# A change to a kernel

A Trainium2 kernel in raw Bass. Each change is traced through the code before it is run; then its result is given, and at the end why.

## The inputs

From the reference program:

~~~python
kernel_name = 'mk_vit_tower_cls_d1_tok_img768_r4_6aee12'
~~~

The reference program's inputs, by name, type and shape:

~~~text
x: float32 [64, 3, 224, 224]
cls_tok: float32 [1, 1, 192]
L0_tok_ln1_g: float32 [768]
L0_tok_ln1_b: float32 [768]
L0_tok_W_proj: float32 [768, 192]
L0_tok_b_proj: float32 [192]
L0_tok_ln2_g: float32 [192]
L0_tok_ln2_b: float32 [192]
L0_tok_pos_embedding: float32 [1, 197, 192]
L0_tok_cls_token: float32 [1, 1, 192]
L0_attn_qkv_w: float32 [2304, 192]
L0_attn_proj_w: float32 [192, 768]
L0_attn_proj_b: float32 [192]
L0_attn_tab_kv: float32 [30, 64]
L0_attn_tab_kh: float32 [30, 64]
L0_attn_tab_vv: float32 [30, 64]
L0_attn_tab_vh: float32 [30, 64]
L0_ffn_w_fc_sh: float32 [192, 192]
L0_ffn_w_proj_sh: float32 [192, 192]
L0_ffn_w1: float32 [8, 192, 192]
L0_ffn_w2: float32 [8, 192, 192]
L0_ffn_router_w: float32 [8, 192]
L0_ffn_balance_bias: float32 [8]
~~~

## The kernel

This version passes the check below. Parts that the changes do not touch are left out, as marked.

~~~python
import numpy as np
import concourse.bass as bass
from concourse import mybir
from contextlib import ExitStack
fp32 = mybir.dt.float32
ALU = mybir.AluOpType
ACT = mybir.ActivationFunctionType
AX = mybir.AxisListType
B, CH, IMG, PATCH = 64, 3, 224, 16
SIDE = IMG // PATCH
NTOK = SIDE * SIDE + 2
DIM = 192
PDIM = PATCH * PATCH * CH
HEADS, HD = 12, 64
PAIRS = HEADS // 2
EXPERTS = 8
EPS = 1e-5
SCALE = HD ** -0.5
GB = 8
GROUPS = B // GB
GT = GB * NTOK
HALF = NTOK // 2
TILES = 2 * GB
PRIMED = 1
C0, C1 = 128, DIM - 128
class Steps:
    def __init__(self, eng, sem, base=0):
        self.eng, self.sem, self.base, self.n = eng, sem, base, 0
    def did(self, ins):
        ins.then_inc(self.sem, 1)
        self.n += 1
    def settle(self):
        self.eng.wait_ge(self.sem, self.base + self.n)
    def settle_apart(self, passed):
        self.settle()
        self.eng.sem_inc(passed, 1)
class Memory:
    def __init__(self, nc, ctx, stage):
        self.nc, self.ctx, self.stage = nc, ctx, stage
    def sb(self, name, shape, dt=fp32):
        return self.ctx.enter_context(self.nc.sbuf_tensor(f"{self.stage}_{name}", shape, dt))
    def bank(self, name):
        return self.ctx.enter_context(self.nc.psum_tensor(f"{self.stage}_{name}", [128, 512], fp32))
    def sem(self, name):
        return self.ctx.enter_context(self.nc.semaphore(f"{self.stage}_{name}"))
def view(ap, dims, offset=0):
    return bass.AP(tensor=ap.tensor, offset=ap.offset + offset, ap=[list(ap.ap[0])] + [list(d) for d in dims])
def make_identity(pool, nc, ident, sem):
    nc.gpsimd.memset(ident[:, :], 0.0).then_inc(sem, 1)
    pool.wait_ge(sem, 1)
    nc.gpsimd.affine_select(out=ident[:, :], in_=ident[:, :], compare_op=ALU.not_equal, fill=1.0, base=0,
                            pattern=[[-1, 128]], channel_multiplier=1).then_inc(sem, 1)
def tokens_stage(nc, x, cls_tok, ln1_g, ln1_b, w_proj, b_proj, ln2_g, ln2_b, pos, cls_token, hidden0):
    P = GB * SIDE
    KC = PDIM // 128
    XROW = PATCH * IMG
    with ExitStack() as ctx:
        m = Memory(nc, ctx, "tok")
        pixels = m.sb("pixels", [P, 2, CH, XROW])
        normed = m.sb("normed", [P, 2, PDIM])
        patchT = m.sb("patchT", [128, 2, KC, P])
        w = m.sb("w", [128, 2, CH, DIM])
        g1, b1 = m.sb("g1", [128, 2, CH]), m.sb("b1", [128, 2, CH])
        b1x = m.sb("b1x", [128, KC, P])
# ... lines 65 to 77 stand in the diff
        ident = m.sb("ident", [128, 128])
        t_bank = [[m.bank(f"t{v}{i}") for i in range(2)] for v in range(2)]
        y_bank = [m.bank(f"y{v}") for v in range(2)]
        pixels_in = [m.sem(f"pixels_in{s}") for s in range(2)]
# ... lines 82 to 99 stand in the diff
                        sp.dma_start(pixels[SIDE * j:SIDE * (j + 1), s, :, :],
# ... lines 101 to 107 stand in the diff
                load(0, 0)
                load(1, 1)
                with sp.Fori(0, (GROUPS - 2) // 2) as pair:
                    gg = pair * 2
                    for s in range(2):
# ... lines 113 to 118 stand in the diff
                    sp.wait_ge(rows_out[s], 16 * GB * (GROUPS // 2) + PRIMED)
# ... lines 120 to 141 stand in the diff
                pool.dma_start(w[:, :, :, :], w_proj.rearrange("(h q c) d -> q h c d", q=128, c=CH)).then_inc(consts_in, 16)
                for dst, src in ((g1, ln1_g), (b1, ln1_b)):
                    pool.dma_start(dst[:, :, :], src.rearrange("(h q c) -> q h c", q=128, c=CH)).then_inc(consts_in, 16)
                for dst, src in ((bias, b_proj), (g2, ln2_g), (b2, ln2_b)):
                    pool.dma_start(dst[:, :], bass.AP(tensor=src.tensor, offset=src.offset, ap=[[0, P], [1, DIM]])
                                   ).then_inc(consts_in, 16)
                for j in range(GB):
                    pool.dma_start(posb[SIDE * j:SIDE * (j + 1), :, :],
                                   pos[0, 1:SIDE * SIDE + 1, :].rearrange("(r w) d -> r w d", w=SIDE)).then_inc(consts_in, 16)
                for dst, src in ((cls[:, 0, :], cls_tok[0, 0, :]), (cls[:, 1, :], cls_token[0, 0, :]), (clsp[:, :], pos[0, 0, :])):
                    pool.dma_start(dst, bass.AP(tensor=src.tensor, offset=src.offset, ap=[[0, B], [1, DIM]])
                                   ).then_inc(consts_in, 16)
                pool.wait_ge(consts_in, 16 * CONSTS)
                nc.gpsimd.tensor_tensor(cls[:, 1, :], cls[:, 1, :], clsp[:, :], ALU.add).then_inc(cls_made, 1)
                nc.gpsimd.tensor_tensor(posb[:, :, :], posb[:, :, :],
                                        view(b2[:, :], [[0, SIDE], [1, DIM]]), ALU.add).then_inc(posb_made, 1)
                pool.wait_ge(cls_made, 1)
                pool.dma_start(hidden0[:, 0:2, :], cls[:, :, :]).then_inc(cls_out, 16)
                pool.wait_ge(posb_made, 1)
                with pool.Fori(0, GROUPS // 2) as pair:
# ... lines 162 to 175 stand in the diff
                dve.wait_ge(consts_in, 16 * CONSTS)
                nc.vector.memset(eps[:, :], EPS)
                for k in range(KC):
                    ins = nc.vector.tensor_copy(b1x[:, k, :], b1[:, k % 2, k // 2:k // 2 + 1].broadcast_to([128, P]))
                ins.then_inc(b1x_made, 1)
                dve.wait_ge(bias_full, 1)
                nc.vector.tensor_tensor(bias[:, :], y_bank[0][0:P, 0:DIM], bias[:, :], ALU.add)
                for k in range(KC):
# ... lines 184 to 235 stand in the diff
                for k in range(KC):
                    ins = nc.tensor.matmul(y_bank[0][0:P, 0:DIM], b1x[:, k, :], w[:, k % 2, k // 2, :], start=(k == 0), stop=(k == KC - 1))
                ins.then_inc(bias_full, 1)
                pe.wait_ge(w_scaled, 1)
                pe.wait_ge(ident_made, 2)
                def turn(wv, t, g):
                    v = wv % 2
                    pe.wait_ge(normed_made, t + 1)
                    if wv >= 2:
                        pe.wait_ge(patchT_made, t - 1 + PRIMED)
                    else:
                        pe.wait_ge(patchT_made, g * SIDE + PRIMED)
                    for k in range(KC):
                        ins = nc.tensor.transpose(t_bank[v][k // 3][:, (k % 3) * P:(k % 3 + 1) * P],
                                                  normed[:, v, 128 * k:128 * (k + 1)], ident[0:P, 0:P])
                    ins.then_inc(turned, 1)
                def project(wv, t, g):
# ... lines 253 to 261 stand in the diff
                    ins.then_inc(projected, 1)
                with pe.Fori(0, GROUPS) as g:
                    for wv in range(SIDE + 1):
                        if wv < SIDE:
                            turn(wv, g * SIDE + wv, g)
                        if wv:
                            project(wv - 1, g * SIDE + wv - 1, g)
def attention_stage(nc, hidden0, qkv_w, proj_w, proj_b, tab_kv, tab_kh, tab_vv, tab_vh, hidden1):
    ROWS = 30
    EXT = 32
    NG = 30
    CLSG = 15
    HC = 396
    UNIT = TILES
    STEPS = PAIRS * UNIT
    TURN, FIRST, LAST = 8, 20, 16
    with ExitStack() as ctx:
        m = Memory(nc, ctx, "att")
        hid = m.sb("hid", [HALF, TILES, DIM])
        resid = m.sb("resid", [HALF, TILES, DIM])
        norm = m.sb("norm", [HALF, 4, DIM])
        xT0, xT1 = m.sb("xT0", [C0, GT]), m.sb("xT1", [C1, GT])
        wT0, wT1 = m.sb("wT0", [C0, 3, PAIRS, 128]), m.sb("wT1", [C1, 3, PAIRS, 128])
        pw = m.sb("pw", [128, PAIRS, DIM])
        pbias = m.sb("pbias", [HALF, DIM])
        raw = m.sb("raw", [128, 2, 256])
        q2 = m.sb("q2", [128, GT])
        qx, kx = m.sb("qx", [128, 2, 2, GT]), m.sb("kx", [128, 2, 2, GT])
        vx = m.sb("vx", [HALF, 2, TILES, 160])
        oT = m.sb("oT", [128, 2, GT])
        rx = m.sb("rx", [96, 2, GT])
        tq = m.sb("tq", [128, NG, 64])
        tv = m.sb("tv", [96, NG, 128])
        tabT = m.sb("tabT", [128, 2, ROWS])
        onehot = m.sb("onehot", [EXT, 1 + 15 * SIDE])
        rowhot = m.sb("rowhot", [EXT, 1 + 15 * SIDE])
        ident = m.sb("ident", [128, 128])
        prob = m.sb("prob", [HALF, 2, 2, NTOK])
        probT = m.sb("probT", [HALF, 2, 2 * NTOK])
        npeak, total = m.sb("npeak", [HALF, 2, 2]), m.sb("total", [HALF, 2, 2])
        stat, mv, sd = m.sb("stat", [HALF, TILES, 6]), m.sb("mv", [HALF, TILES, 2]), m.sb("sd", [HALF, TILES, 1])
        eps = m.sb("eps", [128, 1])
        p_bank = [m.bank(f"p{i}") for i in range(2)]
        s_bank = [m.bank(f"s{i}") for i in range(2)]
        t_bank = [m.bank(f"t{i}") for i in range(2)]
        o_bank = [m.bank(f"o{i}") for i in range(2)]
        mv_made, sd_made = m.sem("mv_made"), m.sem("sd_made")
        consts_in, onehot_made, zeroed = m.sem("consts_in"), m.sem("onehot_made"), m.sem("zeroed")
        tables_in, tables_made, raw_in = m.sem("tables_in"), m.sem("tables_made"), [m.sem(f"raw_in{i}") for i in range(2)]
        hid_in, resid_made = m.sem("hid_in"), m.sem("resid_made")
        norm_made, dve_step, passed = m.sem("norm_made"), m.sem("dve_step"), m.sem("passed")
        full = [m.sem(f"full{i}") for i in range(2)]
        free = [m.sem(f"free{i}") for i in range(2)]
        prep_full, prep_free = m.sem("prep_full"), m.sem("prep_free")
        scores, peaks, exps, probs, turned, probT_made, outs, outs_used = (
            m.sem("scores"), m.sem("peaks"), m.sem("exps"), m.sem("probs"), m.sem("turned"), m.sem("probT_made"),
            m.sem("outs"), m.sem("outs_used"))
        hidden_out = m.sem("hidden_out")
        h0_tiles = hidden0.rearrange("b (h p) d -> p (b h) d", p=HALF)
        h1_tiles = hidden1.rearrange("b (h p) d -> p (b h) d", p=HALF)
        QROWS = 3 * HEADS * HD
        def q_cols(a):
            if a < CLSG:
                row = 14 - a
                return 1 + SIDE * row, (SIDE if row < SIDE else 1), 1
            if a == CLSG:
                return 0, 1, 1
            return 1 + (13 - (a - 16)), SIDE, SIDE
        def group_rhs(src, a):
            off, n, step = q_cols(a)
            return view(src, [[NTOK, GB], [step, n]], off)
        ROWBANKS = [[(CLSG, 0)] + [(14 - r, 1 + SIDE * r) for r in range(4)],
                    [(14 - r, SIDE * (r - 4)) for r in range(4, 8)],
                    [(14 - r, SIDE * (r - 8)) for r in range(8, 12)],
                    [(14 - r, SIDE * (r - 12)) for r in range(12, 15)]]
        ROWSPAN = [(0, 57), (57, 56), (113, 56), (169, 29)]
        COLBANKS = [range(0, 4), range(4, 8), range(8, 12), range(12, 14)]
        def prep_jobs():
            return [("qkv", t) for t in range(QROWS // 128)] + [("proj", p) for p in range(PAIRS)]
        def first_jobs(p):
# ... lines 342 to 357 left out
        with nc.Block() as block:
            @block.sync
            def _(sp):
                for s in (hidden_out, *free):
                    sp.sem_inc(s, PRIMED)
                sp.dma_start(hid[:, :, :], h0_tiles[:, 0:TILES, :]).then_inc(hid_in, 16)
                with sp.Fori(0, GROUPS) as g:
                    sp.wait_ge(norm_made, (g + 1) * TURN)
                    sp.wait_ge(resid_made, g + 1)
                    sp.dma_start(hid[:, :, :], h0_tiles[:, bass.ds(((g + 1) % GROUPS) * TILES, TILES), :]).then_inc(hid_in, 16)
                    for bank in range(2):
                        sp.wait_ge(free[bank], (g + 1) * G_JOBS + PRIMED)
                    sp.dma_start(h1_tiles[:, bass.ds(g * TILES, TILES), :], resid[:, :, :]).then_inc(hidden_out, 16)
                sp.wait_ge(hid_in, 16 * (GROUPS + 1))
                sp.wait_ge(hidden_out, 16 * GROUPS + PRIMED)
            @block.gpsimd
            def _(pool):
# ... lines 375 to 382 left out
                for n, (dst, pattern, base, mult, op, fill) in enumerate((
# ... lines 384 to 389 left out
                    nc.gpsimd.affine_select(out=dst, in_=dst, compare_op=op, fill=fill, base=base, pattern=pattern,
                                            channel_multiplier=mult).then_inc(onehot_made, 1)
                pool.wait_ge(onehot_made, 8)
                nc.gpsimd.tensor_tensor(onehot[:, :], onehot[:, :], rowhot[:, :], ALU.add).then_inc(onehot_made, 1)
# ... lines 394 to 417 left out
                with pool.Fori(0, GROUPS) as g:
                    pool.wait_ge(hid_in, g * 16 + 16)
                    pool.wait_ge(hidden_out, g * 16 + PRIMED)
                    nc.gpsimd.tensor_tensor(resid[:, :, :], hid[:, :, :], view(pbias[:, :], [[0, TILES], [1, DIM]]),
                                            ALU.add).then_inc(resid_made, 1)
            @block.scalar
            def _(act):
# ... lines 425 to 435 left out
                nc.scalar.activation(sd[:, :, :], mv[:, :, 1:2], ACT.Sqrt, bias=eps[0:HALF, :]).then_inc(sd_made, 1)
                with act.Fori(0, GROUPS) as g:
                    base = g * G_JOBS
                    def job(kind, p, j):
# ... lines 440 to 448 left out
                        elif j < 4:
                            cols = slice(j * HC, (j + 1) * HC)
                            nc.scalar.activation(q2[:, cols], bank[:, 0:HC], ACT.Copy, scale=SCALE)
                            nc.scalar.activation(qx[0:64, s, 0, cols], bank[0:64, 0:HC], ACT.Copy, scale=SCALE)
                            ins = nc.scalar.activation(qx[64:128, s, 1, cols], bank[64:128, 0:HC], ACT.Copy, scale=SCALE)
# ... lines 454 to 457 left out
                        elif j < 12:
                            first, n = ROWSPAN[j - 8]
                            for src, lo, head in ((32, 64, 0), (0, 32, 1)):
                                ins = nc.scalar.activation(view(qx[lo:lo + 32, s, head, :], [[NTOK, GB], [1, n]], first),
                                                           view(bank[src:src + 32, :], [[n, GB], [1, n]]), ACT.Copy)
                        else:
                            ins = nc.scalar.activation(
                                view(vx[:, s, 4 * (j - 16):4 * (j - 15), :], [[160, 4], [96, 2], [1, HD]]),
                                view(bank[0:HALF, :], [[128, 4], [HD, 2], [1, HD]]), ACT.Copy)
# ... lines 467 to 469 left out
                    for i in range(STEPS + 2):
                        n = g * STEPS + i
                        if i < STEPS:
                            act.wait_ge(peaks, n + 1)
                            if i >= 2:
                                act.wait_ge(turned, n - 1)
                            for h in range(2):
                                ins = nc.scalar.activation(prob[:, i % 2, h, :], s_bank[i % 2][0:HALF, h * NTOK:(h + 1) * NTOK],
                                                           ACT.Exp, bias=npeak[:, i % 2, h:h + 1],
# ... lines 479 to 482 left out
                        if i >= 2:
                            act.wait_ge(turned, n - 2 + 1)
# ... lines 485 to 489 left out
                    nc.scalar.activation(sd[:, :, :], mv[:, :, 1:2], ACT.Sqrt, bias=eps[0:HALF, :]).then_inc(sd_made, 1)
            @block.vector
            def _(dve):
                nc.vector.memset(eps[:, :], EPS)
                dve.wait_ge(consts_in, 16 * 5)
                dve.wait_ge(zeroed, 1)
                for lo, at in ((0, 32), (64, 0)):
                    src = tabT[lo:lo + 64, :, :]
                    def table(a, na, col, n, which, first, cstep, astep):
                        nc.vector.tensor_copy(tq[lo:lo + 64, a:a + na, at + col:at + col + n],
                                              view(src, [[astep, na], [cstep, n]], which * ROWS + first))
# ... lines 501 to 509 left out
                for s in range(2):
                    for lo, head in ((64, 0), (32, 1)):
                        ins = nc.vector.tensor_copy(view(kx[lo:lo + 32, s, head, :], [[NTOK, GB], [1, NTOK]]),
                                                    view(onehot[:, :], [[0, GB], [1, NTOK]]))
# ... lines 514 to 522 left out
                for h in range(2):
                    dve.wait_ge(prep_full, 1 + h + len(prep_jobs()))
                    for s in range(2):
                        ins = nc.vector.tensor_copy(view(vx[:, s, h:h + 1, 64:96], [[2 * 160, GB], [1, EXT]]),
                                                    view(s_bank[h][0:HALF, 0:EXT], [[0, GB], [1, EXT]]))
                ins.then_inc(tables_made, 1)
                PER_GROUP = 1 + STEPS + TILES
                st = Steps(dve, dve_step, 0)
                dve.wait_ge(hid_in, 16)
                for t in range(TILES):
                    ins = nc.vector.bn_stats(stat[:, t, :], hid[:, t, :])
                st.did(ins)
                st.settle_apart(passed)
                for t in range(TILES):
                    ins = nc.vector.bn_aggr(mv[:, t, :], stat[:, t, :])
                ins.then_inc(mv_made, 1)
                with dve.Fori(0, GROUPS) as g:
                    st = Steps(dve, dve_step, 1 + g * PER_GROUP)
                    base = g * G_JOBS
                    dve.wait_ge(sd_made, g + 1)
                    st.did(nc.vector.reciprocal(sd[:, :, :], sd[:, :, :]))
                    st.settle()
                    for j in range(TURN):
                        if j >= 2:
                            dve.wait_ge(full[j % 2], base + j // 2)
                        for t in (2 * j, 2 * j + 1):
                            ins = nc.vector.tensor_scalar(norm[:, t % 4, :], hid[:, t, :], mv[:, t, 0:1], sd[:, t, :],
                                                          ALU.subtract, ALU.mult)
                        ins.then_inc(norm_made, 1)
                    def job(kind, p, j):
                        k, s = order[kind, p, j], p % 2
                        bank, up_to = p_bank[k % 2], base + k // 2 + 1
                        if kind == "first" and 12 <= j < 16:
# ... lines 556 to 561 left out
                            for src, lo, head in ((32, 64, 0), (0, 32, 1)):
                                dst = view(qx[lo:lo + 32, s, head, :], [[NTOK, GB], [SIDE, SIDE], [1, n]], 1 + span[0])
                                ins = nc.vector.tensor_tensor(
                                    dst, view(bank[src:src + 32, :], [[n * SIDE, GB], [1, SIDE], [SIDE, n]]), dst, ALU.add)
                        elif kind == "last" and j < 4:
# ... lines 567 to 570 left out
                            dst = view(oT[:, s, :], [[NTOK, GB], [1, n]], first)
                            ins = nc.vector.tensor_tensor(dst, view(bank[:, :], [[n, GB], [1, n]]), dst, ALU.add)
                        elif kind == "last" and j < 8:
# ... lines 574 to 579 left out
                            dst = view(oT[:, s, :], [[NTOK, GB], [SIDE, SIDE], [1, n]], 1 + span[0])
                            ins = nc.vector.tensor_tensor(
                                dst, view(bank[:, :], [[n * SIDE, GB], [1, SIDE], [SIDE, n]]), dst, ALU.add)
                        elif kind == "last":
# ... lines 584 to 590 left out
                            ins = nc.vector.tensor_tensor(dst, bank[0:HALF, 0:2 * DIM].rearrange("p (t d) -> p t d", t=2),
                                                          dst, ALU.add)
# ... lines 593 to 597 left out
                    for i in range(STEPS + 4):
# ... lines 599 to 612 left out
                        if 1 <= i <= STEPS:
                            j = i - 1
                            dve.wait_ge(exps, n - 1 + 1)
                            st.did(nc.vector.reciprocal(total[:, j % 2, :], total[:, j % 2, :]))
                            st.settle()
                            for h in range(2):
                                ins = nc.vector.tensor_scalar(prob[:, j % 2, h, :], prob[:, j % 2, h, :],
                                                              total[:, j % 2, h:h + 1], None, ALU.mult)
# ... lines 621 to 624 left out
                        if 4 * UNIT <= i < 5 * UNIT:
# ... lines 626 to 628 left out
                            st.did(nc.vector.bn_stats(stat[:, t, :], hid[:, t, :]))
                        elif 5 * UNIT <= i < 6 * UNIT:
                            t = i - 5 * UNIT
                            if t == 0:
                                st.settle_apart(passed)
                            ins = nc.vector.bn_aggr(mv[:, t, :], stat[:, t, :])
# ... lines 635 to 638 left out
                    assert st.n == PER_GROUP
            @block.tensor
            def _(pe):
# ... lines 642 to 660 left out
                with pe.Fori(0, GROUPS) as g:
# ... lines 662 to 665 left out
                    def job(kind, p, j):
# ... lines 667 to 689 left out
                        elif kind == "first" and j < 12:
                            n = ROWSPAN[j - 8][1]
                            for a, col in ROWBANKS[j - 8]:
                                ins = nc.tensor.matmul(view(bank[0:64, :], [[n, GB], [1, q_cols(a)[1]]], col), tq[:, a, :],
                                                       group_rhs(q2[:, :], a), start=True, stop=True)
                        elif kind == "first" and j < 16:
                            span = COLBANKS[j - 12]
                            n = len(span)
                            for i, c in enumerate(span):
                                ins = nc.tensor.matmul(view(bank[0:64, :], [[n * SIDE, GB], [1, SIDE]], i * SIDE), tq[:, 16 + 13 - c, :],
# ... lines 700 to 706 left out
                        elif j < 4:
                            n = ROWSPAN[j][1]
                            for a, col in ROWBANKS[j]:
                                ins = nc.tensor.matmul(view(bank[:, :], [[n, GB], [1, q_cols(a)[1]]], col), tv[:, a, :],
                                                       group_rhs(rx[:, s, :], a), start=True, stop=True)
                        elif j < 8:
                            span = COLBANKS[j - 4]
                            n = len(span)
                            for i, c in enumerate(span):
                                ins = nc.tensor.matmul(view(bank[:, :], [[n * SIDE, GB], [1, SIDE]], i * SIDE), tv[:, 16 + 13 - c, :],
# ... lines 717 to 725 left out
                    for i in range(STEPS + 3):
# ... lines 727 to 740 left out
                        if 2 <= i < STEPS + 2:
# ... lines 742 to 750 left out
                            ins.then_inc(turned, 1)
# ... lines 752 to 768 left out
def experts_stage(nc, hidden1, w_fc_sh, w_proj_sh, w1, w2, router_w, balance_bias, out):
    TB = 3
# ... lines 771 to 775 left out
    with ExitStack() as ctx:
# ... lines 777 to 788 left out
        stat, mv, sd = m.sb("stat", [128, TB, 6]), m.sb("mv", [128, TB, 2]), m.sb("sd", [128, TB, 1])
        eps = m.sb("eps", [128, 1])
        mv_made, sd_made = m.sem("mv_made"), m.sem("sd_made")
# ... lines 792 to 796 left out
        y_bank = [m.bank(f"y{i}") for i in range(3)]
        r_bank = m.bank("r")
        w_in, ranks_made, hid_in = m.sem("w_in"), m.sem("ranks_made"), [m.sem(f"hid_in{i}") for i in range(2)]
        norm_made, turned, xT_made, dve_step = m.sem("norm_made"), m.sem("turned"), m.sem("xT_made"), m.sem("dve_step")
        routed, expo_made, passed = m.sem("routed"), m.sem("expo_made"), m.sem("passed")
        up_done, relu_made, squared = m.sem("up_done"), [m.sem(f"relu_made{i}") for i in range(2)], m.sem("squared")
        down_done, summed, acc_out = m.sem("down_done"), m.sem("summed"), [m.sem(f"acc_out{i}") for i in range(2)]
# ... lines 804 to 808 left out
        UPS = [12, 13] + list(range(12))
        with nc.Block() as block:
            @block.sync
            def _(sp):
                for s in (down_done, turned, *acc_out, xT_made, *relu_made, summed):
                    sp.sem_inc(s, PRIMED)
                def load(it, s):
                    sp.dma_start(hid[:, s, :, :], h_tiles[:, bass.ds(it * TB, TB), :]).then_inc(hid_in[s], 16)
                def store(it, s):
                    sp.wait_ge(summed, (it + 1) * TB * MLPS + PRIMED)
                    sp.dma_start(o_tiles[:, bass.ds(it * TB, TB), :], acc[:, s, :, :]).then_inc(acc_out[s], 16)
                load(0, 0)
                load(1, 1)
                with sp.Fori(0, (BLOCKS - 3) // 2) as pair:
                    ii = pair * 2
# ... lines 824 to 830 left out
                sp.wait_ge(acc_out[0], 16 * (BLOCKS // 2 + 1) + PRIMED)
                sp.wait_ge(acc_out[1], 16 * (BLOCKS // 2) + PRIMED)
            @block.gpsimd
            def _(pool):
# ... lines 835 to 851 left out
                with pool.Fori(0, BLOCKS) as it:
                    pool.wait_ge(down_done, it * TB * MLPS + PRIMED)
                    for n in range(HT):
                        j = UPS[n]
                        rows = 64 if j == 13 else 128
                        pool.wait_ge(relu_made[n % 2], it * (HT // 2) + n // 2 + 1 + PRIMED)
                        nc.gpsimd.tensor_tensor(hidden[0:rows, j, :], relu[0:rows, n % 4, :], relu[0:rows, n % 4, :], ALU.mult
                                                ).then_inc(squared, 1)
            @block.scalar
            def _(act):
                def turn_copy(k, s):
                    act.wait_ge(mv_made, k + 1)
                    nc.scalar.activation(sd[:, :, :], mv[:, :, 1:2], ACT.Sqrt, bias=eps[:, :]).then_inc(sd_made, 1)
                    act.wait_ge(turned, k + 1 + PRIMED)
                    nc.scalar.activation(xT0[:, s, :], t_bank[0][:, 0:BT], ACT.Copy)
                    nc.scalar.activation(xT1[:, s, :], t_bank[1][0:C1, 0:BT], ACT.Copy).then_inc(xT_made, 1)
                def body(it, s, last=False):
                    act.wait_ge(routed, it + 1)
                    nc.scalar.activation(expo[:, :, :], r_bank[:, 0:TB * EXPERTS].rearrange("p (t e) -> p t e", t=TB),
                                         ACT.Exp, scale=-1.0).then_inc(expo_made, 1)
# ... lines 872 to 879 left out
                with act.Fori(0, (BLOCKS - 1) // 2) as pair:
                    ii = pair * 2
# ... lines 882 to 885 left out
            def _(dve):
                def layernorm(k, s, st):
                    for t in range(TB):
                        ins = nc.vector.bn_stats(stat[:, t, :], hid[:, s, t, :])
                    st.did(ins)
                    st.settle_apart(passed)
                    for t in range(TB):
                        ins = nc.vector.bn_aggr(mv[:, t, :], stat[:, t, :])
                    ins.then_inc(mv_made, 1)
                    dve.wait_ge(sd_made, k + 1)
                    st.did(nc.vector.reciprocal(sd[:, :, :], sd[:, :, :]))
                    st.settle()
                    dve.wait_ge(turned, k + PRIMED)
                    for t in range(TB):
                        ins = nc.vector.tensor_scalar(norm[:, t, :], hid[:, s, t, :], mv[:, t, 0:1], sd[:, t, :],
                                                      ALU.subtract, ALU.mult)
                    ins.then_inc(norm_made, 1)
                def route(it, st):
                    def step(ins):
                        st.did(ins)
                        st.settle()
                    def wide(ap):
                        return view(ap, [[1, TB], [0, EXPERTS]])
                    def const(ap):
                        return view(ap, [[0, TB], [1, EXPERTS]])
                    dve.wait_ge(expo_made, it + 1)
                    step(nc.vector.tensor_scalar(expo[:, :, :], expo[:, :, :], 1.0, None, ALU.add))
                    step(nc.vector.reciprocal(sc[:, :, :], expo[:, :, :]))
                    step(nc.vector.tensor_tensor(sb_[:, :, :], sc[:, :, :], const(bb[:, :]), ALU.add))
                    cur = sb_
                    for pick in (first, second):
                        step(nc.vector.tensor_reduce(top[:, :, 0], cur[:, :, :], AX.X, ALU.max))
                        step(nc.vector.tensor_tensor(eq[:, :, :], cur[:, :, :], wide(top[:, :, 0]), ALU.is_equal))
                        step(nc.vector.tensor_tensor(eq[:, :, :], eq[:, :, :], const(ranks[:, :]), ALU.mult))
                        step(nc.vector.tensor_reduce(top[:, :, 0], eq[:, :, :], AX.X, ALU.max))
                        step(nc.vector.tensor_tensor(pick[:, :, :], eq[:, :, :], wide(top[:, :, 0]), ALU.is_equal))
                        if pick is first:
                            step(nc.vector.scalar_tensor_tensor(left[:, :, :], first[:, :, :], -1e30, sb_[:, :, :], ALU.mult, ALU.add))
                            cur = left
                    step(nc.vector.tensor_tensor(eq[:, :, :], first[:, :, :], second[:, :, :], ALU.add))
                    step(nc.vector.tensor_tensor(weight[:, :, :], eq[:, :, :], sc[:, :, :], ALU.mult))
                    step(nc.vector.reduce_sum(top[:, :, 0], weight[:, :, :], AX.X))
                    step(nc.vector.tensor_scalar(top[:, :, :], top[:, :, :], 1e-20, None, ALU.add))
                    step(nc.vector.reciprocal(top[:, :, :], top[:, :, :]))
                    step(nc.vector.tensor_tensor(gate[:, :, :], weight[:, :, :], wide(top[:, :, 0]), ALU.mult))
                R = 20
                KI = 2 + R
                def relus(it):
                    for n in range(HT // 2):
                        rows = 64 if UPS[2 * n + 1] == 13 else 128
# ... lines 936 to 938 left out
                        nc.vector.tensor_scalar(relu[0:rows, (2 * n + 1) % 4, :], h_bank[1][0:rows, 0:BT], 0.0, None, ALU.max
                                                ).then_inc(relu_made[1], 1)
                def sums(it, s, k):
                    e = DOWNS[k][0]
                    for t in range(TB):
                        n = it * TB * MLPS + k * TB + t
                        dve.wait_ge(down_done, n + 1 + PRIMED)
                        y = y_bank[t][:, 0:DIM]
                        if k == 0:
                            nc.vector.tensor_tensor(acc[:, s, t, :], y, hid[:, s, t, :], ALU.add).then_inc(summed, 1)
                        else:
                            if t == 0:
                                dve.wait_ge(summed, it * TB * MLPS + k * TB + PRIMED)
                            nc.vector.scalar_tensor_tensor(acc[:, s, t, :], y, gate[:, t, e:e + 1], acc[:, s, t, :],
                                                           ALU.mult, ALU.add).then_inc(summed, 1)
                def body(it, s, stores, next_loaded):
                    st = Steps(dve, dve_step, 2 + it * KI)
                    route(it, st)
# ... lines 957 to 960 left out
                    if next_loaded is not None:
                        dve.wait_ge(hid_in[1 - s], next_loaded)
                        layernorm(it + 1, 1 - s, st)
                        assert st.n == KI, st.n
# ... lines 965 to 968 left out
                nc.vector.memset(eps[:, :], EPS)
                dve.wait_ge(hid_in[0], 16)
                layernorm(0, 0, Steps(dve, dve_step, 0))
                with dve.Fori(0, (BLOCKS - 1) // 2) as pair:
                    ii = pair * 2
# ... lines 974 to 977 left out
            def _(pe):
                def turn(k):
# ... lines 980 to 985 left out
                    ins.then_inc(turned, 1)
                def up(it, s, n):
                    j = UPS[n]
                    rows = 64 if j == 13 else 128
# ... lines 990 to 993 left out
                    o = h_bank[n % 2][0:rows, 0:BT]
                    nc.tensor.matmul(o, up0[:, 128 * j:128 * j + rows], xT0[:, s, :], start=True, stop=False)
                    nc.tensor.matmul(o, up1[:, 128 * j:128 * j + rows], xT1[:, s, :], start=False, stop=True).then_inc(up_done, 1)
                def down_(it, k):
                    for t in range(TB):
# ... lines 999 to 1004 left out
                        for i, (j, r0, rows) in enumerate(parts):
                            ins = nc.tensor.matmul(y_bank[t][:, 0:DIM], hidden[r0:r0 + rows, j, t * 128:(t + 1) * 128],
                                                   down[r0:r0 + rows, j, :], start=(i == 0), stop=(i == len(parts) - 1))
# ... lines 1008 to 1028 left out
                with pe.Fori(0, (BLOCKS - 1) // 2) as pair:
                    ii = pair * 2
# ... lines 1031 to 1044 left out
def kernel(**inputs):
# ... lines 1046 to 1049 left out
    for name in _INS:
        a = np.ascontiguousarray(inputs[name])
        arrays[f"in_{name}"] = a
        args.append(nc.dram_tensor(f"in_{name}", a.shape, mybir.dt.from_np(a.dtype), kind="ExternalInput").ap())
# ... lines 1054 to 1057 left out
~~~

## The check

Each version is built for the chip and then run in the instruction-level simulator with its race detector on. The run must end, and the outputs must be finite and agree with the reference within bounds. A version can fail by a data race, a semaphore race, a deadlock, NaN or inf, wrong values, a read of memory that it has not written, or a refusal by the build. The simulator fills memory that was never written with NaN and refuses most reads of bytes that still belong to an earlier tile. The race detector takes semaphore waits and drains, with what follows from them, as order. Queue order serves between TensorE's matmuls and transposes, except in the row-tile case below; on another engine it does not order a compute instruction's write after an earlier compute instruction's read, whatever the distance. It also counts as data races, when nothing orders them, two engines on one PSUM bank and 32-partition quadrant, reads included; two matmuls from different row tiles of one tiling mode into one bank and quadrant; and two Pool instructions in which different Q7 cores both read or both write the same 16 partitions, the cores being counted from each operand's start partition. A wait on an engine's compute instruction covers its earlier compute instructions. Most reads of SBUF or PSUM bytes last written under another tensor's name are refused, padding included.

## Change 1, to the kernel above

~~~diff
--- before.py
+++ after.py
@@ -65,13 +65,11 @@
         bias = m.sb("bias", [P, DIM])
         g2, b2 = m.sb("g2", [P, DIM]), m.sb("b2", [P, DIM])
         posb = m.sb("posb", [P, SIDE, DIM])
-        stat1, mv1, sd1 = m.sb("stat1", [P, 2, CH, 6]), m.sb("mv1", [P, 2, 2]), m.sb("sd1", [P, 2, 1])
         eps = m.sb("eps", [128, 1])
-        stat2, mv2, sd2 = m.sb("stat2", [P, 2, 6]), m.sb("mv2", [P, 2, 2]), m.sb("sd2", [P, 2, 1])
-        mv1_made, sd1_made, mv2_made, sd2_made = m.sem("mv1_made"), m.sem("sd1_made"), m.sem("mv2_made"), m.sem("sd2_made")
-        y = m.sb("y", [P, 2, DIM])
-        yn = m.sb("yn", [P, 2, DIM])
-        yg = m.sb("yg", [P, 2, DIM])
+        stat1, mv1 = m.sb("stat1", [P, SIDE, CH, 6]), m.sb("mv1", [P, SIDE, 2])
+        rstd1, shift1 = m.sb("rstd1", [P, SIDE, 1]), m.sb("shift1", [P, SIDE, 1])
+        stat2, mv2, rstd2 = m.sb("stat2", [P, SIDE, 6]), m.sb("mv2", [P, SIDE, 2]), m.sb("rstd2", [P, SIDE, 1])
+        y = m.sb("y", [P, SIDE, DIM])
         rows = m.sb("rows", [P, 2, SIDE, DIM])
         cls = m.sb("cls", [B, 2, DIM])
         clsp = m.sb("clsp", [B, DIM])
@@ -82,18 +80,20 @@
         consts_in, ident_made = m.sem("consts_in"), m.sem("ident_made")
         bias_full, w_scaled = m.sem("bias_full"), m.sem("w_scaled")
         dve_step, pool_step, passed = m.sem("dve_step"), m.sem("pool_step"), m.sem("passed")
-        normed_made, turned, patchT_made = m.sem("normed_made"), m.sem("turned"), m.sem("patchT_made")
-        projected, y_made, yn_made, row_made = m.sem("projected"), m.sem("y_made"), m.sem("yn_made"), m.sem("row_made")
+        mv1_made, sd1_made, shift1_made = m.sem("mv1_made"), m.sem("sd1_made"), m.sem("shift1_made")
+        mv2_made, sd2_made, y_made = m.sem("mv2_made"), m.sem("sd2_made"), m.sem("y_made")
+        normed_made, turned, patchT_made, projected = (m.sem("normed_made"), m.sem("turned"), m.sem("patchT_made"),
+                                                       m.sem("projected"))
+        rows_normed, rows_made = m.sem("rows_normed"), m.sem("rows_made")
         rows_out = [m.sem(f"rows_out{s}") for s in range(2)]
-        pixels_used, b1x_made, cls_made, cls_out, posb_made = (m.sem("pixels_used"), m.sem("b1x_made"),
-                                                              m.sem("cls_made"), m.sem("cls_out"), m.sem("posb_made"))
+        b1x_made, cls_made, cls_out, posb_made = m.sem("b1x_made"), m.sem("cls_made"), m.sem("cls_out"), m.sem("posb_made")
         x_rows = x.rearrange("b c (r p) w -> b r c (p w)", p=PATCH)
         hid_rows = hidden0[:, 2:NTOK, :].rearrange("b (r w) d -> b r w d", w=SIDE)
         CONSTS = 3 + 3 + GB + 3
         with nc.Block() as block:
             @block.sync
             def _(sp):
-                for s in (*rows_out, turned, row_made, patchT_made, yn_made):
+                for s in (*rows_out, turned, patchT_made, y_made):
                     sp.sem_inc(s, PRIMED)
                 def load(g, s):
                     for j in range(GB):
@@ -101,7 +101,7 @@
                                      x_rows[bass.ds(g * GB + j, 1)].rearrange("a r c n -> (a r) c n")
                                      ).then_inc(pixels_in[s], 16)
                 def store(g, s):
-                    sp.wait_ge(row_made, (g + 1) * SIDE + PRIMED)
+                    sp.wait_ge(rows_made, g + 1)
                     for j in range(GB):
                         sp.dma_start(hid_rows[bass.ds(g * GB + j, 1)].rearrange("a r w d -> (a r) w d"),
                                      rows[SIDE * j:SIDE * (j + 1), s, :, :]).then_inc(rows_out[s], 16)
@@ -113,6 +113,7 @@
                         sp.wait_ge(normed_made, (gg + s + 1) * SIDE)
                         load(gg + s + 2, s)
                         store(gg + s, s)
+                sp.sem_inc(pixels_in[0], 16 * GB)
                 for s in range(2):
                     store(GROUPS - 2 + s, s)
                 for s in range(2):
@@ -120,22 +121,36 @@
             @block.scalar
             def _(act):
                 act.wait_ge(b1x_made, 1)
-                with act.Fori(0, GROUPS) as g:
-                    for wv in range(SIDE + 1):
-                        if wv < SIDE:
+                def deviation1(n):
+                    act.wait_ge(mv1_made, n)
+                    nc.scalar.activation(rstd1[:, :, :], mv1[:, :, 1:2], ACT.Sqrt, bias=eps[0:P, :]).then_inc(sd1_made, 1)
+                def normalise(s, wv, t):
+                    v = wv % 2
+                    if wv >= 2:
+                        act.wait_ge(turned, t - 1 + PRIMED)
+                    px = view(pixels[:, s, 0, :], [[IMG, CH * PATCH], [1, PATCH]], wv * PATCH)
+                    nc.scalar.activation(view(normed[:, v, :], [[PATCH, CH * PATCH], [1, PATCH]]), px, ACT.Identity,
+                                         bias=shift1[:, wv, :], scale=rstd1[:, wv, :]).then_inc(normed_made, 1)
+                deviation1(1)
+                with act.Fori(0, GROUPS // 2) as pair:
+                    gg = pair * 2
+                    for s in range(2):
+                        g = gg + s
+                        act.wait_ge(shift1_made, g + 1)
+                        normalise(s, 0, g * SIDE)
+                        for wv in range(SIDE):
                             v, t = wv % 2, g * SIDE + wv
-                            act.wait_ge(mv1_made, t + 1)
-                            nc.scalar.activation(sd1[:, v, :], mv1[:, v, 1:2], ACT.Sqrt, bias=eps[0:P, :]).then_inc(sd1_made, 1)
+                            if wv + 1 < SIDE:
+                                normalise(s, wv + 1, t + 1)
                             act.wait_ge(turned, t + 1 + PRIMED)
                             for i in range(2):
                                 ins = nc.scalar.activation(patchT[:, v, 3 * i:3 * i + 3, :],
                                                            t_bank[v][i][:, 0:3 * P].rearrange("p (k n) -> p k n", k=3),
                                                            ACT.Copy)
                             ins.then_inc(patchT_made, 1)
-                        if wv:
-                            v, t = (wv - 1) % 2, g * SIDE + wv - 1
-                            act.wait_ge(mv2_made, t + 1)
-                            nc.scalar.activation(sd2[:, v, :], mv2[:, v, 1:2], ACT.Sqrt, bias=eps[0:P, :]).then_inc(sd2_made, 1)
+                        deviation1(g + 2)
+                        act.wait_ge(mv2_made, g + 1)
+                        nc.scalar.activation(rstd2[:, :, :], mv2[:, :, 1:2], ACT.Sqrt, bias=eps[0:P, :]).then_inc(sd2_made, 1)
             @block.gpsimd
             def _(pool):
                 make_identity(pool, nc, ident, ident_made)
@@ -162,14 +177,11 @@
                     gg = pair * 2
                     for s in range(2):
                         g = gg + s
-                        pool.wait_ge(rows_out[s], gg * (8 * GB) + PRIMED)
-                        for wv in range(SIDE):
-                            v = wv % 2
-                            t = g * SIDE + wv
-                            pool.wait_ge(yn_made, t + 1 + PRIMED)
-                            nc.gpsimd.tensor_tensor(yg[:, v, :], yn[:, v, :], g2[:, :], ALU.mult).then_inc(pool_step, 1)
-                            pool.wait_ge(pool_step, t + 1)
-                            nc.gpsimd.tensor_tensor(rows[:, s, wv, :], yg[:, v, :], posb[:, wv, :], ALU.add).then_inc(row_made, 1)
+                        pool.wait_ge(rows_normed, g + 1)
+                        nc.gpsimd.tensor_tensor(rows[:, s, :, :], rows[:, s, :, :], view(g2[:, :], [[0, SIDE], [1, DIM]]), ALU.mult
+                                                ).then_inc(pool_step, 1)
+                        pool.wait_ge(pool_step, g + 1)
+                        nc.gpsimd.tensor_tensor(rows[:, s, :, :], rows[:, s, :, :], posb[:, :, :], ALU.add).then_inc(rows_made, 1)
                 pool.wait_ge(cls_out, 16)
             @block.vector
             def _(dve):
@@ -184,52 +196,63 @@
                     ins = nc.vector.tensor_scalar(w[:, k % 2, k // 2, :], w[:, k % 2, k // 2, :], g1[:, k % 2, k // 2:k // 2 + 1], None, ALU.mult)
                 ins.then_inc(w_scaled, 1)
                 dve.wait_ge(w_scaled, 1)
-                def front(g, s, wv, t, st):
-                    v = wv % 2
-                    px = pixels[:, s, :, :].rearrange("p c (y w z) -> p c y w z", w=SIDE, z=PATCH)[:, :, :, wv, :]
+                def statistics1(s, wv):
+                    px = view(pixels[:, s, 0, :], [[IMG, CH * PATCH], [1, PATCH]], wv * PATCH)
                     for c in range(CH):
-                        ins = nc.vector.bn_stats(stat1[:, v, c, :], px[:, c, :, :])
-                    st.did(ins)
+                        ins = nc.vector.bn_stats(stat1[:, wv, c, :], view(pixels[:, s, c, :], [[IMG, PATCH], [1, PATCH]], wv * PATCH))
+                    return ins
+                def aggregate(st, mv, stat, made):
                     st.settle_apart(passed)
-                    nc.vector.bn_aggr(mv1[:, v, :], stat1[:, v, :, :]).then_inc(mv1_made, 1)
-                    dve.wait_ge(sd1_made, t + 1)
-                    st.did(nc.vector.reciprocal(sd1[:, v, :], sd1[:, v, :]))
+                    for wv in range(SIDE):
+                        ins = nc.vector.bn_aggr(mv[:, wv, :], stat[:, wv, :, :] if len(stat.shape) == 4 else stat[:, wv, :])
+                    ins.then_inc(made, 1)
+                def scale_shift1(st, n):
+                    dve.wait_ge(sd1_made, n)
+                    st.did(nc.vector.reciprocal(rstd1[:, :, :], rstd1[:, :, :]))
                     st.settle()
-                    if wv >= 2:
-                        dve.wait_ge(turned, t - 1 + PRIMED)
-                    else:
-                        dve.wait_ge(turned, g * SIDE + PRIMED)
-                    nc.vector.tensor_scalar(normed[:, v, :].rearrange("p (c y z) -> p c y z", c=CH, z=PATCH), px,
-                                            mv1[:, v, 0:1], sd1[:, v, :], ALU.subtract, ALU.mult).then_inc(normed_made, 1)
-                def back(wv, t, st):
-                    v = wv % 2
-                    dve.wait_ge(projected, t + 1)
-                    st.did(nc.vector.tensor_tensor(y[:, v, :], y_bank[v][0:P, 0:DIM], bias[:, :], ALU.add))
-                    st.settle()
-                    st.did(nc.vector.bn_stats(stat2[:, v, :], y[:, v, :]))
-                    st.settle_apart(passed)
-                    nc.vector.bn_aggr(mv2[:, v, :], stat2[:, v, :]).then_inc(mv2_made, 1)
-                    dve.wait_ge(sd2_made, t + 1)
-                    st.did(nc.vector.reciprocal(sd2[:, v, :], sd2[:, v, :]))
-                    st.settle()
-                    if wv >= 2:
-                        dve.wait_ge(row_made, t - 1 + PRIMED)
-                    nc.vector.tensor_scalar(yn[:, v, :], y[:, v, :], mv2[:, v, 0:1], sd2[:, v, :],
-                                            ALU.subtract, ALU.mult).then_inc(yn_made, 1)
-                PER_GROUP = SIDE * 5
+                    nc.vector.scalar_tensor_tensor(shift1[:, :, :], mv1[:, :, 0:1], -1.0, rstd1[:, :, :], ALU.mult, ALU.mult
+                                                   ).then_inc(shift1_made, 1)
+                st = Steps(dve, dve_step, 0)
+                dve.wait_ge(pixels_in[0], 16 * GB)
+                for wv in range(SIDE):
+                    ins = statistics1(0, wv)
+                st.did(ins)
+                aggregate(st, mv1, stat1, mv1_made)
+                scale_shift1(st, 1)
+                PER_GROUP = SIDE + 3
                 with dve.Fori(0, GROUPS // 2) as pair:
                     gg = pair * 2
                     for s in range(2):
                         g = gg + s
-                        st = Steps(dve, dve_step, g * PER_GROUP)
-                        dve.wait_ge(pixels_in[s], gg * (8 * GB) + 16 * GB)
-                        dve.wait_ge(row_made, g * SIDE + PRIMED)
+                        st = Steps(dve, dve_step, 2 + g * PER_GROUP)
+                        dve.wait_ge(pixels_in[1 - s], gg * (8 * GB) + 16 * GB * (s + 1))
                         for wv in range(SIDE + 1):
+                            t = g * SIDE + wv - 1
+                            if wv:
+                                dve.wait_ge(projected, t + 1)
+                                nc.vector.tensor_tensor(y[:, wv - 1, :], y_bank[(wv - 1) % 2][0:P, 0:DIM], bias[:, :], ALU.add
+                                                        ).then_inc(y_made, 1)
                             if wv < SIDE:
-                                front(g, s, wv, g * SIDE + wv, st)
+                                ins = statistics1(1 - s, wv)
+                                if wv == SIDE - 1:
+                                    st.did(ins)
                             if wv:
-                                back(wv - 1, g * SIDE + wv - 1, st)
-                        assert st.n == PER_GROUP
+                                dve.wait_ge(y_made, t + 1 + PRIMED)
+                                st.did(nc.vector.bn_stats(stat2[:, wv - 1, :], y[:, wv - 1, :]))
+                        dve.wait_ge(normed_made, (g + 1) * SIDE)
+                        aggregate(st, mv1, stat1, mv1_made)
+                        aggregate(st, mv2, stat2, mv2_made)
+                        scale_shift1(st, g + 2)
+                        dve.wait_ge(sd2_made, g + 1)
+                        st.did(nc.vector.reciprocal(rstd2[:, :, :], rstd2[:, :, :]))
+                        st.settle()
+                        dve.wait_ge(rows_out[s], gg * (8 * GB) + PRIMED)
+                        for wv in range(SIDE):
+                            ins = nc.vector.tensor_scalar(rows[:, s, wv, :], y[:, wv, :], mv2[:, wv, 0:1], rstd2[:, wv, :],
+                                                          ALU.subtract, ALU.mult)
+                            if wv == SIDE - 1:
+                                ins.then_inc(rows_normed, 1)
+                        assert st.n == PER_GROUP, st.n
             @block.tensor
             def _(pe):
                 pe.wait_ge(b1x_made, 1)
@@ -253,9 +276,9 @@
                     v = wv % 2
                     pe.wait_ge(patchT_made, t + 1 + PRIMED)
                     if wv >= 2:
-                        pe.wait_ge(yn_made, t - 1 + PRIMED)
+                        pe.wait_ge(y_made, t - 1 + PRIMED)
                     else:
-                        pe.wait_ge(yn_made, g * SIDE + PRIMED)
+                        pe.wait_ge(y_made, g * SIDE + PRIMED)
                     for k in range(KC):
                         ins = nc.tensor.matmul(y_bank[v][0:P, 0:DIM], patchT[:, v, k, :], w[:, k % 2, k // 2, :],
                                                start=(k == 0), stop=(k == KC - 1))
~~~

### Trace

**Step 1, the hunks in order.**
- 65: `stat1`, `mv1`, `rstd1`, `shift1`, `stat2`, `mv2`, `rstd2`, `y` get one slot per column (SIDE = 14). `yn` and `yg` go.
- 82: semaphores are renamed. `row_made`, `yn_made`, `pixels_used` go. `rows_normed`, `rows_made`, `shift1_made` come. `y_made` is primed.
- 101 and 113: the store waits `rows_made`. Sync adds 128 to `pixels_in[0]` after its loop.
- 120: ScalarE now normalises, with `shift1` as bias and `rstd1` as scale.
- 162: Pool does two whole-group operations in place on `rows`.
- 184: VectorE computes statistics one group ahead, adds the bias into `y`, and writes `rows`.
- 253: PE's `project` waits `y_made`.

**Step 2, pixels counts.** Each load adds 8·16 = 128. VectorE waits `gg * (8 * GB) + 16 * GB * (s + 1)` on slot 1-s.
- g=0: slot 1 ≥ 128, group 1.
- g=1: slot 0 ≥ 256, group 2.
- g=5: slot 0 ≥ 512, group 6.
- g=6: slot 1 ≥ 512, group 7.
- g=7: slot 0 ≥ 640. Four loads give 512, and the extra `sem_inc` gives 640.

Could the extra 128 meet the g=5 wait before group 6 lands? Sync reaches it only after `store(5, 1)`, which waits `rows_made` ≥ 6. That follows from `rows_normed` = 6, which VectorE gives after its g=5 wait passed. The increment is therefore later than that wait, and the semaphore is sound. At g=7 the statistics read group 6's pixels again, which are written bytes, and the result goes unused.

**Step 3, pixel overwrite.** `load(g+2, s)` waits `normed_made` ≥ (g+1)·14. ScalarE normalises group g only after `shift1_made` ≥ g+1, and VectorE gives that after the statistics of g. Both readers are done.

**Step 4, step counts.** The prologue makes 2 `did` calls, which is the base 2. One group makes 1 (last statistics) + 14 (`bn_stats` on `y`) + 1 + 1 reciprocals = 17 = SIDE + 3. The assertion holds. `mv1_made` reaches 9, and `deviation1(g + 2)` asks for 9 at most; `sd1_made` ≥ 9 is met likewise.

**Step 5, first-norm buffers.** Can ScalarE's Sqrt overwrite `rstd1` under its own pending normalise reads? It waits `mv1_made` g+2, which VectorE gives after `dve.wait_ge(normed_made, (g + 1) * SIDE)`; all 14 reads are done. The same line protects `shift1`, and protects `mv1` from the earlier `scalar_tensor_tensor` read through `shift1_made`. `stat1` is rewritten after `sd1_made`, which follows the last `bn_aggr`. The affine form scale·x + bias with bias = -mean·rstd gives the right value. The view strides agree: channel pitch 3584 = 16·224, so 48 rows of step 224 cover three channels.

**Step 6, normed, patchT and banks.** `normalise` for wv ≥ 2 waits `turned` t-1+1. For wv 0 and 1 of a new group, ScalarE has already waited for every turn of the last group. `patchT` slot v is written after turn(t), which PE issues after project(t-2), so its reads are covered. `y_bank[v]` is rewritten after `y_made` t-1+1, or g·14+1 for the first two columns. No bank is shared while open.

**Step 7, `y`.** In group g it is written by
`nc.vector.tensor_tensor(y[:, wv - 1, :], y_bank[...], bias[:, :], ALU.add)`
and read by `bn_stats` after `dve.wait_ge(y_made, t + 1 + PRIMED)`. That read-after-write is closed. The last reader in the group is `nc.vector.tensor_scalar(rows[:, s, wv, :], y[:, wv, :], ...)`, whose last instance increments `rows_normed`.

What orders the next group's write of `y[:, 0, :]` after that read? Take g=0 to g=1. After the fourteen `tensor_scalar` operations, VectorE waits `pixels_in[0]` ≥ 256, runs three `bn_stats` on pixels without an increment, waits `projected` ≥ 15, and writes `y[:, 0, :]`. No wait on a VectorE semaphore stands in between.

Does `pixels_in[0]` ≥ 256 imply the reads? `load(2, 0)` is issued after `normed_made` ≥ 14, before `store(0, 0)` waits for rows; it follows from ScalarE's work alone.

Does `projected` ≥ 15? Project t=14 needs `patchT_made` ≥ 16 and `y_made` ≥ 15. The latter counts the adds of group 0, earlier than the row reads. The former goes back to ScalarE, whose last VectorE waits are `shift1_made` ≥ 2, `mv1_made` ≥ 2 and `mv2_made` ≥ 1. All three are given in group 0 before the `rows` loop. No path returns from `rows_normed` or `rows_made` to VectorE here.

The old code had `dve.wait_ge(row_made, g * SIDE + PRIMED)` at the head of the group, which ordered the previous group's readers. It is removed with nothing in its place. Between the two accesses only VectorE's queue order remains, and the check does not take that for a write after an earlier read at any distance.

**Step 8, extent.** Column 1 is written after the wait `y_made` for column 0 of the same group. That wait is on a later VectorE instruction, so it covers every earlier `tensor_scalar`. Only `y[:, 0, :]` is exposed, at each of the seven group boundaries.

**Step 9, second-norm buffers and rows.** `mv2` is rewritten after `settle_apart`, which waits on `bn_stats` later than the old row reads. `rstd2` is rewritten after `mv2_made`, later again. `stat2` is protected by `sd2_made`. `rows` slot s waits `rows_out[s]` for the store of g-2; Pool's in-place pair is separated by `pool_step`.

**Step 10, progress and space.** VectorE at g needs load g+1, which needs `normed_made` of g-1 and rows of g-2; no cycle appears. SBUF is about 150 KiB of 208.

**Step 11, forecast.** Space, counts, values and semaphores hold up. The unordered pair on `y[:, 0, :]`, the row `tensor_scalar` read of group g-1 against the bias add of group g, stands on every schedule because no wait joins them. The Trainium skill's VectorE page warns that the pipeline drain is no visibility fence, which gives no rescue. A data race is expected.

Verdict before the run: it fails with a data race (chance of passing: 8 in 100).

### Result

The version failed with a data race.

~~~text
RaceCondition: Single-core race (core 0)
WRITE(tok_y) without proper synchronization with prior op READ(tok_y) which is DVE instruction #174, but this WRITE is only synchronized with DVE instructions through #173.
Prior Instruction I-932 : DVE TensorScalarPtr wait:S[tok_rows_out0]>=R[DVE_tmp_929] out=[dt.float32@tok_rows_set:[[5376, 112], [1, 192]]] in=[dt.float32@tok_y_set:[[2688, 112], [1, 192]], dt.float32@tok_mv2_set:[[28, 112], [1, 1]], dt.float32@tok_rstd2_set:[[14, 112], [1, 1]]] op0=AluOpType.subtract reverse0=False op1=AluOpType.mult reverse1=False apply_transpose=False is_tensor_scalar_addr=False is_scalar_tensor_tensor=False is_tensor_tensor_scan=False negate_second_output=False 
Current Instruction I-955 : DVE TensorTensor wait:S[tok_projected]>=R[DVE_tmp_952] out=[dt.float32@tok_y_set:[[2688, 112], [1, 192]]] in=[dt.float32@tok_y0_set:[[512, 112], [1, 192]], dt.float32@tok_bias_set:[[192, 112], [1, 192]]] op=AluOpType.add  update:S[tok_y_made]++1
~~~

## Trying a fix

Step 7 found this fault. READ(tok_y), instruction #174 (I-932), is its row `tensor_scalar`; WRITE(tok_y), I-955, is the next group's bias add, synchronized only through #173. A repair needs one VectorE wait on `rows_normed`; after the row loop it counts g + 1.

~~~diff
--- before.py
+++ after.py
@@ -253,4 +253,5 @@
                             if wv == SIDE - 1:
                                 ins.then_inc(rows_normed, 1)
+                        dve.wait_ge(rows_normed, g + 1)
                         assert st.n == PER_GROUP, st.n
             @block.tensor
~~~

The last row operation of group g raises `rows_normed` to g + 1, and a wait on it covers the earlier row reads, so the next write of `y` is ordered. The increment precedes the wait in the same queue and needs nothing from the next group, so no deadlock arises. The step count and space stay the same. The remaining risk is a second race hidden behind this one; the other buffers trace clean. Chance of passing: 88 in 100.

The patched version passed the check.

The pass bears out the missing order on column 0 of `y`; the patched version was not run on a chip. The wait cures the fault. It also puts the next group's three column-0 `bn_stats` after the last row operations, which the write of `y` does not require, and after the last group it guards no later write. A wait for `rows_normed` ≥ g just ahead of the wv = 1 bias add is another place.

## Why change 1 failed

The deciding rule is the check's: on VectorE, queue order does not order a write after an earlier read. Before the change, `dve.wait_ge(row_made, g * SIDE + PRIMED)` stood at the group head. It counted Pool's rows, each made after `yn_made`, which the `tensor_scalar` reading `y` raised.

On a chip harm is unlikely (not run). The Trainium skill's TensorE page calls VectorE's queue strict FIFO, and 13 `tensor_scalar` and three `bn_stats` lie between. The stale data measured on its VectorE page is a read after a write, which one intervening op removes.

The trace in hindsight. Step 7 decided it: it followed both waits of the group boundary back to their sources and found that neither passes through the row reads. Step 8 rightly confined the exposure to column 0. Recounted, the waits 128, 256, 512, 512, 640, the 17 steps per group, `patchT_made` ≥ 16 and about 151 KiB of SBUF agree with the code. The patched version leaves the lines of steps 2 to 6, 9 and 10 unchanged, and its run bears out their counts. Its added wait also orders VectorE's own accesses at each group end, so the run alone does not prove VectorE's orders across groups in the failing version; those rest on the waits that the steps name. No step rested on left-out lines.

To carry over. When a change removes a wait at a loop head and makes a buffer reused once per group, look for a completion wait between the group's last VectorE read and the next group's first VectorE write of each slot.
